# A change to a kernel

A Trainium2 kernel in raw Bass for eight cores. Each change is traced through the code before it is run; then its result is given, and at the end why.

## The inputs

From the reference program:

~~~python
kernel_name = 'mk_dlrm_tower_d1_rec_r8_030a97'
~~~

The reference program's inputs, by name, type and shape, before any split over the cores:

~~~text
dense_ctx: float32 [2048, 16]
ids: int32 [2048, 40]
tbl_0: float32 [12500, 32]
tbl_1: float32 [1250, 32]
tbl_2: float32 [12500, 32]
tbl_3: float32 [125000, 32]
tbl_4: float32 [1000, 32]
tbl_5: float32 [1250, 32]
tbl_6: float32 [12500, 32]
tbl_7: float32 [1250, 32]
tbl_8: float32 [125000, 32]
tbl_9: float32 [1000, 32]
tbl_10: float32 [1000, 32]
tbl_11: float32 [12500, 32]
tbl_12: float32 [1250, 32]
tbl_13: float32 [12500, 32]
tbl_14: float32 [1000, 32]
tbl_15: float32 [1250, 32]
tbl_16: float32 [1000, 32]
tbl_17: float32 [125000, 32]
tbl_18: float32 [12500, 32]
tbl_19: float32 [12500, 32]
tbl_20: float32 [12500, 32]
tbl_21: float32 [1250, 32]
tbl_22: float32 [12500, 32]
tbl_23: float32 [1000, 32]
tbl_24: float32 [1250, 32]
tbl_25: float32 [1250, 32]
tbl_26: float32 [1250, 32]
tbl_27: float32 [1000, 32]
tbl_28: float32 [12500, 32]
tbl_29: float32 [12500, 32]
tbl_30: float32 [12500, 32]
tbl_31: float32 [12500, 32]
tbl_32: float32 [1000, 32]
tbl_33: float32 [1000, 32]
tbl_34: float32 [12500, 32]
tbl_35: float32 [1000, 32]
tbl_36: float32 [12500, 32]
tbl_37: float32 [1250, 32]
tbl_38: float32 [1000, 32]
tbl_39: float32 [1000, 32]
W_top1: float32 [796, 512]
b_top1: float32 [512]
W_top2: float32 [512, 256]
b_top2: float32 [256]
W_top3: float32 [256, 1]
L0_rec_bilinear_matrices: float32 [780, 32, 32]
~~~

## The kernel

This version passes the check below. Parts that the changes do not touch are left out, as marked.

~~~python
from contextlib import ExitStack
import numpy as np
import concourse.bass as bass
from concourse import mybir
F32 = mybir.dt.float32
F32R = mybir.dt.float32r
I32 = mybir.dt.int32
ALU = mybir.AluOpType
ACT = mybir.ActivationFunctionType
AX = mybir.AxisListType
CORES = 8
NF = 40
E = 32
BATCH = 2048
B = BATCH // CORES
P = 128
TILES = B // P
NPAIR = NF * (NF - 1) // 2
DENSE = 16
H1, H2 = 512, 256
DIN = NPAIR + DENSE
BANK = 512
RUN = BANK // E
FAST = 256
M1, M2 = H1 // P, H2 // P
QUADS = P // E
DRING = 3
SRING = 3
TRING = 3
GMAX = 4
STACKS = 4
GROUPS = [(f, 4) for f in range(NF - 4, 0, -4)] + [(2, 2), (0, 2)]
NG = len(GROUPS)
CHUNKS = (16 * E,) * 5 + (64 * E, 51 * E)
NSEL = 5
UNIT = 2 * CHUNKS[0]
UNITS = NSEL * QUADS * CHUNKS[0] // UNIT
CUTS = 4
PIECES = [(c, n * x // cuts, n * (x + 1) // cuts)
          for c, n in enumerate(CHUNKS) for cuts in [1 if c < NSEL else CUTS] for x in range(cuts)]
NP = len(PIECES)
MLP = [("zt", 0)] + [("h1", m) for m in range(M1)] + [("h2", 0), ("y", 0)]
NMLP = len(MLP)
class Region:
    def __init__(self, b, j0=0, nj=0):
        self.b, self.j0, self.nj = b, j0, nj
        self.tail = b is None
        self.ii = [NF - 1] if self.tail else [2 * b, 2 * b + 1]
        self.n = NF // 2 if self.tail else 2 * nj
        self.kind = None
        self.z = self.w = None
        self.block = None
        self.off = None
    def runs(self):
        if self.tail:
            runs = [(NF - 1, a, min(RUN, self.n - a)) for a in range(0, self.n, RUN)]
        else:
            runs = [(i, x * self.nj, self.nj) for x, i in enumerate(self.ii)]
        return [(i, a * E, max(nj * E, FAST)) for i, a, nj in runs]
    def pairs(self):
        if self.tail:
            return [(NF - 1, j) for j in range(0, NF, 2)]
        return [(i, self.j0 + x + k) for x, i in enumerate(self.ii) for k in range(self.nj)]
class Plan:
    D_RUNS = (12, 15, 29, 31, 32)
    TAIL_AT = -11
    LATE_D = 2
    LOAD_AFTER = (-1, 0, -1, -1, 0, 1, -1, 0)
    TWO_SLOTS = 7
    POOL_BLK = (2, 3, 4)
    POOL_LEFT = (16, 16, 16)
    DVE_BLK = (0,)
    ACT_D = ((2,), (1, 2))
    ACT_PAIRS = 3
    URGENT = {"hi_w": -27.5, "lo_w": -11, "unit": 15, "save": 18, "hi": -7, "lo": 0, "tr": -34.5, "stack": -24,
              "mult": 28, "reduce": -36.5, "step": 0.5, "sum": 2, "bsum": -21, "mlp": 18.5, "mlp_save": -1,
              "pre": 13.5, "asum": -2}
    URGENT_LAST = {"hi_w": 32.5, "lo_w": -1, "unit": -5.5, "save": -22, "hi": -23.5, "lo": 2, "tr": -15,
                   "stack": -27.5, "mult": 8.5, "reduce": -4, "step": 2, "sum": 1, "bsum": -21, "mlp": 1,
                   "mlp_save": 6.5, "pre": -11.5, "asum": 3}
    NUDGE = {"step 62": -18, "sum 8 3": 15, "mlp 5 0": 12, "reduce 38": 12, "stack 1 6": 6, "hi 1 9": -6,
             "step 65": 6, "step 59": -3, "sum 7 14": -12, "sum 1 15": 6, "mult 53": -12, "lo_w 7": 6, "sum 3 16": -3}
    LOOK = 220
    ACT_FIXED, DVE_FIXED, SIGNAL, PASS = 60, 69, 350, 100
    GATHER_AT, GATHER = 7250, 1040
    LOAD_AT, LOAD = 4700, 730
    COPY_AT, COPY, COPY_AHEAD = 4510, 740, -11
    ACT_SUM = 214
    WARM = 34000
    def __init__(self):
# ... lines 91 to 122 left out
        self.ns = ns = len(steps)
        self.end = TILES * ns
        self.nblk = len(self.blk_n)
        self.blk_z = [sum(self.blk_n[:k]) for k in range(self.nblk)]
        self.blk_first = [min(s for s, r in enumerate(steps) if r.block == k) for k in range(self.nblk)]
        self.blk_last = [max(s for s, r in enumerate(steps) if r.block == k) for k in range(self.nblk)]
        self.blk_steps = [[s for s, r in enumerate(steps) if r.block == k] for k in range(self.nblk)]
        self.d_steps = [s for s, r in enumerate(steps) if r.kind == "D"]
        self.d_index = {s: k for k, s in enumerate(self.d_steps)}
        self.nd = len(self.d_steps)
        assert all(d < self.nd - self.LATE_D for d in self.ACT_D[-1])
        self.act_no = {g: x + 1 for x, g in enumerate(
            t * ns + self.d_steps[d] for t in range(TILES) for d in sorted(self.ACT_D[t]))}
        self.red_no = {g: x + 1 for x, g in enumerate(
            g for g in range(self.end) if (steps[g % ns].kind == "D" and g not in self.act_no) or
            (g >= (TILES - 1) * ns and steps[g % ns].block in self.DVE_BLK))}
        z = self.zd = sum(self.blk_n)
        late = self.d_steps[self.nd - self.LATE_D:]
# ... lines 141 to 161 left out
        for r in steps:
            for k, pr in enumerate(r.pairs()):
                self.rows[r.z + k] = pr
        self.w_pairs = [pr for r in steps for pr in r.pairs()]
        assert sorted((min(p), max(p)) for p in self.w_pairs) == [(i, j) for i in range(NF) for j in range(i + 1, NF)]
        self.pieces = [(u * UNIT, (u + 1) * UNIT, ("unit", u)) for u in range(UNITS)]
        self.chunk_at, a = [], 0
        for c, n in enumerate(CHUNKS):
            self.chunk_at.append(a)
            if c >= NSEL:
# ... lines 172 to 182 left out
        assert seen == len(self.pieces)
        of = {i: q for q, (f, n) in enumerate(GROUPS) for i in range(f, f + n)}
        self.x_need = [max(of[i] for i in r.ii) for r in steps]
        self.x_first = [min(s for s, r in enumerate(steps) if not r.tail and any(of[i] == q for i in r.ii))
                        for q in range(NG)]
        self.x_last = [max(s for s, r in enumerate(steps) if any(of[i] == q for i in r.ii)) for q in range(NG)]
        self.load_first = {}
        for q in range(NG):
            uses = [s for s, r in enumerate(steps) if any(of[j] == q for _, j in r.pairs())]
            self.load_first.setdefault(min(uses), []).append(q)
        self.rows_left = [E] * (TILES * self.nblk)
        for b, left in zip(self.POOL_BLK, self.POOL_LEFT):
            self.rows_left[self.nblk + b] = left
        for b in self.DVE_BLK:
            self.rows_left[(TILES - 1) * self.nblk + b] = 1
        counts = {"zt": self.kz, "h1": self.kc, "h2": M1 * M2, "y": M2}
        self.mlp_count = [counts[what] for what, _ in MLP]
        self.plan_orders()
    def plan_orders(self):
        steps, ns, nblk, end = self.steps, self.ns, self.nblk, self.end
        U = self.URGENT
        def gathered(t, q):
            f, n = GROUPS[q]
            return self.GATHER_AT + self.GATHER * (t * NF + NF - f)
        loaded = [self.LOAD_AT + self.LOAD * x for x in range(NSEL)]
        at = loaded[-1]
        for x in range(NSEL, NP):
            q = self.LOAD_AFTER[x - NSEL]
            at = max(at, gathered(0, q) if q >= 0 else 0) + self.LOAD
            loaded.append(at)
        done = {}
        copied = {}
        def when(what):
            kind = what[0]
            if kind == "gathered":
                return gathered(*what[1:])
            if kind == "loaded":
                return loaded[what[1]]
# ... lines 221 to 230 left out
            if kind == "added":
                if what not in done:
# ... lines 233 to 237 left out
                    if None in x:
                        return None
                    done[what] = max(x + [gathered(TILES - 1, NG - 1) - 1500]) + 150 + 2.1 * E // 2 * steps[g % ns].n
                return done[what]
            return done.get(what)
        self.pool_steps = [(TILES - 1) * ns + s for b in self.POOL_BLK for s in self.blk_steps[b]]
        def act(n):
            return n / 1.2 + self.ACT_FIXED
        def dve(n):
            return n / 0.96 + self.DVE_FIXED
        need = [(min(s for s, w in enumerate(self.w_need) if ("unit", u) in w)) for u in range(UNITS)]
        need_w = [need[PIECES[x][0] * (UNITS // NSEL)] if x < NSEL else
                  min(s for s, w in enumerate(self.w_need) if ("copy", PIECES[x][0], 0) in w) - self.COPY_AHEAD
                  for x in range(NP)]
        kinds = {}
        def add(kind, what, engines, waits, urgency, t=0):
            lead = (self.URGENT_LAST if t else U)[kind] + self.NUDGE.get(" ".join(map(str, what)), 0)
            kinds.setdefault(kind, []).append((what, engines, waits, urgency + lead))
        for x, (c, lo, hi) in enumerate(PIECES):
            add("hi_w", ("hi_w", x), {"act": act(hi - lo) + 40}, [("loaded", x)], need_w[x])
            add("lo_w", ("lo_w", x), {"dve": dve(hi - lo)}, [("hi_w", x)], need_w[x])
        for u in range(UNITS):
            add("unit", ("unit", u), {"pe": 4 * 216}, [("lo_w", u // (UNITS // NSEL))], need[u])
            add("save", ("save", u), {"act": act(UNIT), "dve": dve(UNIT)}, [("unit", u)], need[u])
        for t in range(TILES):
            for q, (f, n) in enumerate(GROUPS):
                g, k = t * ns + self.x_first[q], t * NG + q
                old = [("tr",) + divmod(k - SRING, NG)] if k >= SRING else []
                add("hi", ("hi", t, q), {"act": act(n * E) + 40}, [("gathered", t, q)] + old, g, t)
                add("lo", ("lo", t, q), {"dve": dve(n * E)}, [("hi", t, q)], g, t)
                free = [("unit", UNITS - 1)] if f < 2 * QUADS and not t else []
# ... lines 269 to 272 left out
        def summed(g):
            if g not in self.act_no:
                return ("reduce", g)
            n = steps[g % ns].n
            return ("asum", g, (n - 1) // self.ACT_PAIRS * self.ACT_PAIRS)
        for g in range(end):
# ... lines 279 to 285 left out
            if r.kind == "D":
# ... lines 287 to 289 left out
                else:
                    waits += [("lo_w", x) for x in range(NSEL)]
            elif s == self.blk_first[r.block]:
                k = t * nblk + r.block
                if k == 1:
                    waits.append(("copied", NSEL, QUADS - 1))
                elif k > 1:
                    waits.append(("sum", k - 2, self.rows_left[k - 2] - 1))
            add("mult", ("mult", g), {"dve": dve(r.n * E)}, waits, g, t)
# ... lines 299 to 301 left out
            if g in self.red_no:
                add("reduce", ("reduce", g), {"dve": dve(r.n * E)}, [("mult", g)], g, t)
        for k in range(TILES * nblk - 1):
            t, b = divmod(k, nblk)
            rows = self.rows_left[k]
            by = (k + 2) // nblk * ns + self.blk_first[(k + 2) % nblk] if k + 2 < TILES * nblk else end
            for e in range(rows):
                last = t * ns + self.blk_last[b]
# ... lines 310 to 313 left out
            add("bsum", ("bsum", k), {"act": act(P)}, [("sum", k, rows - 1)], by, t)
        for x, (what, m) in enumerate(MLP):
            g = ns + U["mlp"] * (x + 1) / len(MLP)
            for c in range(self.mlp_count[x]):
# ... lines 318 to 327 left out
        for c in range(nblk - 1):
            add("pre", ("pre", c), {"pe": 2 * M1 * self.PASS}, [("bsum", (TILES - 1) * nblk + c)], end + c)
        free = {"act": 4700, "dve": 1000, "pe": 5000}
        self.order = {e: [] for e in free}
        self.slot, self.before = {}, {}
# ... lines 333 to 337 left out
        def slot_of(what):
            best = None
            for x in slots:
                t = 0 if used[x] is None else when(("save" if used[x][0] == "unit" else "mult", used[x][1]))
                if t is not None and (best is None or t < best[0]):
                    best = (t, x)
            return best
        while any(head[k] < len(v) for k, v in kinds.items()):
            found = {}
            for kind, work in kinds.items():
# ... lines 348 to 356 left out
                else:
                    if kind in ("unit", "step"):
# ... lines 359 to 361 left out
                        ready = max(ready, best[0])
                    if kind == "tr" or (kind == "mlp" and what[2] == 0):
                        if side_stage is not None:
                            continue
# ... lines 366 to 388 left out
            head[kind] += 1
            if kind in ("unit", "step"):
                if what == ("step", end - self.TWO_SLOTS):
                    mine = slot_of(what)[1]
                    self.free_slot = min((x for x in slots if x != mine), key=lambda x: used[x][1])
                    self.free_after = used[self.free_slot][1]
                    slots.remove(self.free_slot)
                x = slot_of(what)[1]
                self.slot[what], self.before[what] = x, used[x]
                used[x] = what
            if kind == "tr":
                side = ("stack",) + what[1:]
            if kind == "mlp":
                x, c = what[1:]
                side, side_stage = ("mlp_save", x), (None if c == self.mlp_count[x] - 1 else x)
def build_tower(nc, args, out, plan):
    steps, ns, nd, nblk = plan.steps, plan.ns, plan.nd, plan.nblk
    kc, kz = plan.kc, plan.kz
    ndmax = max(r.n for r in steps if r.kind == "D")
    tables = [args[f"tbl_{f}"] for f in range(NF)]
    ids, dense = args["ids"], args["dense_ctx"]
    out_rows = out.rearrange("(t b) o -> t (o b)", b=P)
    last = TILES - 1
    with ExitStack() as ctx:
        def sb(name, shape, dt=F32):
            return ctx.enter_context(nc.sbuf_tensor(name, shape, dt))
        def psum(name, shape, dt=F32):
            return ctx.enter_context(nc.psum_tensor(name, shape, dt))
        def sem(name):
            return ctx.enter_context(nc.semaphore(name))
        w_stack = sb("w_stack", [P, NPAIR * E], F32R)
        x_stack = sb("x_stack", [P, (NF + GMAX) * P], F32R)
        prod_blk = [sb(f"prod_blk{k}", [P, E * P]) for k in range(2)]
        prod_d = sb("prod_d", [P, DRING, ndmax * E])
        emb = [sb(f"emb{t}", [P, NF * E]) for t in range(TILES)]
        split = sb("split", [P, SRING, GMAX, 2, E])
        idx = [sb(f"idx{t}", [P, NF], I32) for t in range(TILES)]
        z = [sb(f"z{t}", [P, plan.nz]) for t in range(TILES)]
        zt = [sb(f"zt{t}", [P, kc, P]) for t in range(TILES)]
        h1t = sb("h1t", [P, M1, P])
        h2t = sb("h2t", [P, M2, P])
        y_row = [sb(f"y_row{t}", [1, P]) for t in range(TILES)]
        w1 = sb("w1", [P, kc, H1])
        w2 = sb("w2", [P, M1, H2])
        w3 = sb("w3", [P, M2])
        b1 = sb("b1", [P, M1])
        b2 = sb("b2", [P, M2])
        ident = sb("ident", [P, P])
        t_ps = psum("t_ps", [P, TRING, 2 * BANK])
        side_ps = psum("side_ps", [P, BANK])
        sum_ps = psum("sum_ps", [P, BANK])[:, 0:P]
        sel_zero = sem("sel_zero")
        sel_ready = sem("sel_ready")
        piece_in = [sem(f"piece_in{x}") for x in range(NP)]
        piece_hi = [sem(f"piece_hi{x}") for x in range(NP)]
        piece_split = [sem(f"piece_split{x}") for x in range(NP)]
        unit_made = sem("unit_made")
        unit_saved = [sem(f"unit_saved{u}") for u in range(UNITS)]
        copied = {c: [sem(f"copied{c}_{q}") for q in range(QUADS)] for c in range(NSEL, len(CHUNKS))}
        ident_in = sem("ident_in")
        w1_in = sem("w1_in")
        consts_in = sem("consts_in")
        idx_in = [sem(f"idx_in{t}") for t in range(TILES)]
        dense_in = sem("dense_in")
        gathered = [[sem(f"gathered{t}_{q}") for q in range(NG)] for t in range(TILES)]
        hi_done = sem("hi_done")
        lo_done = sem("lo_done")
        stack_tr = sem("stack_tr")
        stack_ready = sem("stack_ready")
        t_ready = sem("t_ready")
        prod_done = sem("prod_done")
        dsum_done = sem("dsum_done")
        bsum_done = sem("bsum_done")
        bsum_saved = sem("bsum_saved")
        mlp_done = sem("mlp_done")
        mlp_saved = sem("mlp_saved")
        z_end_tr = sem("z_end_tr")
        z_end_saved = sem("z_end_saved")
        h1_end_done = sem("h1_end_done")
        h1_end_act = sem("h1_end_act")
        h1_end_dve = sem("h1_end_dve")
        h2_end_done = sem("h2_end_done")
        h2_end_act = sem("h2_end_act")
        h2_end_dve = sem("h2_end_dve")
        act_summed = sem("act_summed")
        pool_added = sem("pool_added")
        pool_summed = sem("pool_summed")
        y_end_done = sem("y_end_done")
        y_end_saved = sem("y_end_saved")
        y_stored = sem("y_stored")
        raw, hi_part, lo_part = [], [], []
        spare = [prod_d[:].rearrange("p k n -> p (k n)"), emb[last][:, :]]
        n = CHUNKS[0]
        room = [(a, k) for a in spare for k in range(a.shape[1] // n)]
        tail = plan.chunk_at[-1]
        assert len(room) >= NSEL and tail + 2 * NSEL * n <= NPAIR * E
        for c in range(NSEL):
            a, k = room[c]
            raw.append(a[:, k * n:(k + 1) * n])
            hi_part.append(w_stack[:, tail + 2 * c * n:tail + (2 * c + 1) * n])
            lo_part.append(w_stack[:, tail + (2 * c + 1) * n:tail + (2 * c + 2) * n])
        for c, a in ((NSEL, prod_blk[1][:, :]), (NSEL + 1, w1[:].rearrange("p k n -> p (k n)"))):
            n = CHUNKS[c]
            raw.append(a[:, 0:n])
            lo_part.append(a[:, 0:n].bitcast(F32R))
            hi_part.append(a[:, n:2 * n].bitcast(F32R))
        sel = x_stack[:, 0:2 * QUADS * P].rearrange("p (q h m) -> p q h m", h=2, m=P)
        def rows_of(t, q):
            f, n = GROUPS[q]
            return emb[t][:, f * E:(f + n) * E].rearrange("p (f e) -> p f e", e=E)
        def split_of(t, q):
            return split[:, (t * NG + q) % SRING, 0:GROUPS[q][1], :, :]
        def pairs_of(r, t, slot):
            if r.tail:
                xj = emb[t][:, :].rearrange("p (b two e) -> p b two e", two=2, e=E)[:, :, 0, :]
                return t_ps[:, slot, 0:r.n * E].rearrange("p (n e) -> p n e", e=E), xj
            w = emb[t][:, r.j0 * E:(r.j0 + r.nj) * E]
            xj = bass.AP(w.tensor, w.offset, [list(w.ap[0]), [E, 2], [E, r.nj], [1, E]])
            tv = t_ps[:, slot, :].rearrange("p (two n e) -> p two n e", two=2, e=E)
            return tv[:, :, 0:r.nj, :], xj
        def blk_view(k):
            return prod_blk[k % 2][:, :].rearrange("p (e n) -> p e n", n=P)
        def blk_z(k):
            b = k - last * nblk
            return emb[0][:, b * P:b * P + plan.blk_n[b]]
        def x_col(i, t):
            return (i + (GMAX if i >= NF - GMAX and t == 1 else 0)) * P
        h1_end = [t_ps[:, plan.free_slot, x * BANK:x * BANK + M1 // 2 * P] for x in range(2)]
        busy = [x for x in range(TRING) if x != plan.free_slot]
        h2_end = [t_ps[:, busy[0], x * BANK:x * BANK + P] for x in range(M2)]
        y_end = t_ps[0:1, busy[1], 0:P]
        block = ctx.enter_context(nc.Block())
        @block.sync
        def _(sp):
            def load_piece(x):
                c, a, b = PIECES[x]
                sp.dma_start(raw[c][:, a:b], args[f"w_chunk{c}"][:, a:b]).then_inc(piece_in[x], 16)
            def copy_chunk(c):
                for x, (of, _, _) in enumerate(PIECES):
                    if of == c:
                        sp.wait_ge(piece_split[x], 1)
                n = CHUNKS[c]
                for q in range(QUADS):
                    col = plan.chunk_at[c] + q * n
                    for quad in range(QUADS):
                        part = hi_part[c] if quad < QUADS // 2 else lo_part[c]
                        sp.dma_start(w_stack[quad * E:(quad + 1) * E, col:col + n].bitcast(F32),
                                     part[q * E:(q + 1) * E, :].bitcast(F32)).then_inc(copied[c][q], 16)
            sp.dma_start(idx[0][:, :], ids[0:P, :]).then_inc(idx_in[0], 16)
            for x in range(NSEL):
                load_piece(x)
            sp.dma_start(idx[1][:, :], ids[P:2 * P, :]).then_inc(idx_in[1], 16)
            for x in range(NSEL, NP):
                q = plan.LOAD_AFTER[x - NSEL]
                if q >= 0:
                    sp.wait_ge(gathered[0][q], 16 * GROUPS[q][1])
                load_piece(x)
            copy_chunk(NSEL)
            sp.wait_ge(unit_made, UNITS)
            copy_chunk(NSEL + 1)
            zc = plan.z_dense - plan.zd
            for t in range(TILES):
                sp.dma_start(z[t][:, zc:zc + DENSE], dense[t * P:(t + 1) * P, :]).then_inc(dense_in, 16)
            for q in range(QUADS):
                sp.wait_ge(copied[NSEL + 1][q], 16 * QUADS)
            for c, (a, m) in enumerate(plan.kchunks):
                sp.dma_start(w1[0:m, c, :], args["w1"][a:a + m, :]).then_inc(w1_in, 16)
            sp.dma_start(w2[:, :, :], args["W_top2"].rearrange("(k p) n -> p k n", p=P)).then_inc(consts_in, 16)
            sp.dma_start(w3[:, :], args["w3"]).then_inc(consts_in, 16)
            sp.dma_start(b1[:, :], args["b1"]).then_inc(consts_in, 16)
            sp.dma_start(b2[:, :], args["b2"]).then_inc(consts_in, 16)
        @block.gpsimd
        def _(pool):
            for t in range(TILES):
                pool.wait_ge(idx_in[t], 16)
                if t == last:
                    for c in range(NSEL):
                        pool.wait_ge(piece_split[c], 1)
                for q, (f0, n) in enumerate(GROUPS):
                    for f in range(f0 + n - 1, f0 - 1, -1):
                        pool.indirect_dma_start(
                            out=emb[t][:, f * E:(f + 1) * E], out_offset=None, in_=tables[f],
                            in_offset=bass.IndirectOffsetOnAxis(ap=idx[t][:, f:f + 1], axis=0),
                        ).then_inc(gathered[t][q], 16)
            adds = 0
            for b, left in zip(plan.POOL_BLK, plan.POOL_LEFT):
                blk = blk_view(last * nblk + b)
                for x in range(0, len(plan.blk_steps[b]), 2):
                    some = plan.blk_steps[b][x:x + 2]
                    h, mine = E // 2, {}
                    while h >= left:
                        for s in some:
                            a, n = steps[s].off, steps[s].n
                            if h == E // 2:
                                pool.wait_ge(prod_done, last * ns + s + 1)
                            else:
                                pool.wait_ge(pool_added, mine[s])
                            m = pool.tensor_tensor(blk[:, 0:h, a:a + n], blk[:, 0:h, a:a + n],
                                                   blk[:, h:2 * h, a:a + n], ALU.add)
                            if h == left:
                                m.then_inc(pool_summed, 1)
                            else:
                                m.then_inc(pool_added, 1)
                                adds += 1
                                mine[s] = adds
                        h //= 2
        @block.scalar
        def _(act):
            act.dma_start(ident[:, :], args["ident"]).then_inc(ident_in, 16)
            act.wait_ge(ident_in, 16)
            act.wait_ge(sel_zero, 1)
            of_quad = ident[:, :].rearrange("p (q m) -> p q m", m=E).unsqueeze(2).broadcast_to([P, QUADS, 2, E])
            for h in range(2):
                act.copy(sel[:, :, h, h * 64:h * 64 + 64].rearrange("p q (two m) -> p q two m", two=2),
                         of_quad).then_inc(sel_ready, 1)
            for what, *n in plan.order["act"]:
                if what == "hi_w":
                    x, = n
                    c, a, b = PIECES[x]
                    act.wait_ge(piece_in[x], 16)
                    act.copy(hi_part[c][:, a:b], raw[c][:, a:b]).then_inc(piece_hi[x], 1)
                elif what == "save":
                    u, = n
                    act.wait_ge(unit_made, u + 1)
                    act.copy(w_stack[:, u * UNIT:(u + 1) * UNIT],
                             t_ps[:, plan.slot["unit", u], 0:UNIT]).then_inc(unit_saved[u], 1)
                elif what == "hi":
                    t, q = n
                    k = t * NG + q
                    act.wait_ge(gathered[t][q], 16 * GROUPS[q][1])
                    if k >= SRING:
                        act.wait_ge(stack_tr, k - SRING + 1)
                    act.copy(split_of(t, q)[:, :, 0, :].bitcast(F32R), rows_of(t, q)).then_inc(hi_done, 1)
                elif what == "stack":
                    t, q = n
                    act.wait_ge(stack_tr, t * NG + q + 1)
                    f, fields = GROUPS[q]
                    a = x_col(f, t)
                    stacks = x_stack[:, a:a + fields * P].rearrange("k (f two b) -> k f two b", two=2, b=P)
                    for odd in range(2):
                        for half in range(2):
                            act.copy(stacks[64 * half:64 * half + 64, :, odd, :],
                                     side_ps[64 * odd:64 * odd + 64, 0:fields // 2 * P].rearrange(
                                         "k (f b) -> k f b", b=P)).then_inc(stack_ready, 1)
                elif what == "bsum":
                    k, = n
                    act.wait_ge(bsum_done, k + 1)
                    rows = plan.blk_n[k % nblk]
                    act.copy(zt[k // nblk][0:rows, k % nblk, :], sum_ps[0:rows, :]).then_inc(bsum_saved, 1)
                elif what == "asum":
                    g, lo = n
                    t, s = divmod(g, ns)
                    r = steps[s]
                    act.wait_ge(prod_done, g + 1)
                    for x in range(lo, min(r.n, lo + plan.ACT_PAIRS)):
                        pair = prod_d[:, (t * nd + plan.d_index[s]) % DRING, x * E:(x + 1) * E]
                        row = r.z - plan.zd + x
                        i = act.activation(pair, pair, ACT.Copy, accum_out=z[t][:, row:row + 1])
                    if x == r.n - 1:
                        i.then_inc(act_summed, 1)
                else:
                    x, = n
                    stage, m = MLP[x]
                    act.wait_ge(mlp_done, x + 1)
                    if stage == "zt":
                        for c in range(nblk, kc):
                            rows = plan.kchunks[c][1]
                            i = act.copy(zt[0][0:rows, c, :], side_ps[0:rows, (c - nblk) * P:(c - nblk + 1) * P])
                    elif stage == "h1":
                        i = act.activation(h1t[:, m, :], side_ps[:, 0:P], ACT.Relu, bias=b1[:, m:m + 1])
                    elif stage == "h2":
                        for m in range(M2):
                            i = act.activation(h2t[:, m, :], side_ps[:, m * P:(m + 1) * P], ACT.Relu,
                                               bias=b2[:, m:m + 1])
                    else:
                        i = act.copy(y_row[0][:, :], side_ps[0:1, 0:P])
                    i.then_inc(mlp_saved, 1)
                    if stage == "y":
                        act.wait_ge(mlp_saved, NMLP)
                        act.dma_start(out_rows[0:1, :], y_row[0][:, :]).then_inc(y_stored, 16)
            def save_z(c):
                rows = plan.kchunks[c][1]
                act.wait_ge(z_end_tr, c - nblk + 1)
                act.copy(zt[last][0:rows, c, :],
                         side_ps[0:rows, (c - nblk) * P:(c - nblk + 1) * P]).then_inc(z_end_saved, 1)
            save_z(nblk)
            act.wait_ge(bsum_done, TILES * nblk)
            n = plan.blk_n[nblk - 1]
            act.copy(zt[last][0:n, nblk - 1, :], sum_ps[0:n, :]).then_inc(bsum_saved, 1)
            save_z(nblk + 1)
            act.wait_ge(h1_end_done, 1)
            for m in range(M1 // 2):
                act.activation(h1t[:, m, :], h1_end[0][:, m * P:(m + 1) * P], ACT.Relu,
                               bias=b1[:, m:m + 1]).then_inc(h1_end_act, 1)
            act.wait_ge(h2_end_done, 1)
            act.activation(h2t[:, 0, :], h2_end[0], ACT.Relu, bias=b2[:, 0:1]).then_inc(h2_end_act, 1)
            act.wait_ge(y_end_done, 1)
            act.copy(y_row[last][:, :], y_end).then_inc(y_end_saved, 1)
            act.wait_ge(y_end_saved, 1)
            act.dma_start(out_rows[last:last + 1, :], y_row[last][:, :]).then_inc(y_stored, 16)
            act.wait_ge(y_stored, 16 * TILES)
        @block.vector
        def _(dve):
            dve.memset(sel.bitcast(F32), 0.0).then_inc(sel_zero, 1)
            def reduce(g):
                t, b = divmod(g, ns)
                r = steps[b]
                dve.wait_ge(prod_done, g + 1)
                if r.kind == "P":
                    k = t * nblk + r.block
                    part = prod_blk[k % 2][:, r.off * E:(r.off + r.n) * E].rearrange("p (n e) -> p n e", e=E)
                    dve.tensor_reduce(blk_z(k)[:, r.off:r.off + r.n], part, AX.X, ALU.add).then_inc(dsum_done, 1)
                    return
                k = plan.d_index[b]
                dve.tensor_reduce(z[t][:, r.z - plan.zd:r.z - plan.zd + r.n],
                                  prod_d[:, (t * nd + k) % DRING, 0:r.n * E].rearrange("p (n e) -> p n e", e=E),
                                  AX.X, ALU.add).then_inc(dsum_done, 1)
            for what, *n in plan.order["dve"]:
                if what == "lo_w":
                    x, = n
                    c, a, b = PIECES[x]
                    dve.wait_ge(piece_hi[x], 1)
                    dve.tensor_tensor(lo_part[c][:, a:b], raw[c][:, a:b], hi_part[c][:, a:b].bitcast(F32),
                                      ALU.subtract).then_inc(piece_split[x], 1)
                elif what == "save":
                    u, = n
                    dve.wait_ge(unit_made, u + 1)
                    dve.tensor_copy(w_stack[:, u * UNIT:(u + 1) * UNIT],
                                    t_ps[:, plan.slot["unit", u], 0:UNIT]).then_inc(unit_saved[u], 1)
                elif what == "lo":
                    t, q = n
                    dve.wait_ge(gathered[t][q], 16 * GROUPS[q][1])
                    dve.wait_ge(hi_done, t * NG + q + 1)
                    part = split_of(t, q)
                    dve.tensor_tensor(part[:, :, 1, :], rows_of(t, q), part[:, :, 0, :],
                                      ALU.subtract).then_inc(lo_done, 1)
                elif what == "reduce":
                    reduce(n[0])
                else:
                    g, = n
                    t, s = divmod(g, ns)
                    r = steps[s]
                    for q in plan.load_first.get(s, []):
                        dve.wait_ge(gathered[t][q], 16 * GROUPS[q][1])
                    dve.wait_ge(t_ready, g + 1)
                    tv, xj = pairs_of(r, t, plan.slot["step", g])
                    if r.kind == "P":
                        k = t * nblk + r.block
                        if s == plan.blk_first[r.block]:
                            if k == 1:
                                for q in range(QUADS):
                                    dve.wait_ge(copied[NSEL][q], 16 * QUADS)
                            elif k > 1:
                                dve.wait_ge(bsum_done, k - 1)
                        if g in plan.red_no:
                            dst = prod_blk[k % 2][:, r.off * E:(r.off + r.n) * E].rearrange(
                                "p (two n e) -> p two n e", two=2, e=E)
                        else:
                            dst = blk_view(k)[:, :, r.off:r.off + r.n].rearrange("p e (two n) -> p two n e", two=2)
                    else:
                        k = t * nd + plan.d_index[s]
                        if k == 0:
                            for c in range(NSEL):
                                dve.wait_ge(piece_split[c], 1)
                        if k >= DRING:
                            before, d = divmod(k - DRING, nd)
                            before = before * ns + plan.d_steps[d]
                            if before in plan.act_no:
                                dve.wait_ge(act_summed, plan.act_no[before])
                            else:
                                dve.wait_ge(dsum_done, plan.red_no[before])
                        dst = prod_d[:, k % DRING, 0:r.n * E]
                        if r.tail:
                            dst = dst.rearrange("p (n e) -> p n e", e=E)
                        else:
                            dst = dst.rearrange("p (two n e) -> p two n e", two=2, e=E)
                    dve.tensor_tensor(dst, tv, xj, ALU.mult).then_inc(prod_done, 1)
            dve.wait_ge(h1_end_done, 2)
            for m in range(M1 // 2, M1):
                dve.tensor_scalar(h1t[:, m, :], h1_end[1][:, (m - M1 // 2) * P:(m - M1 // 2 + 1) * P],
                                  b1[:, m:m + 1], 0.0, ALU.add, ALU.max).then_inc(h1_end_dve, 1)
            dve.wait_ge(h2_end_done, 2)
            dve.tensor_scalar(h2t[:, 1, :], h2_end[1], b2[:, 1:2], 0.0, ALU.add, ALU.max).then_inc(h2_end_dve, 1)
        @block.tensor
        def _(pe):
            pe.wait_ge(ident_in, 16)
            def sum_block(k, lo, hi):
                n = plan.blk_n[k % nblk]
                left = plan.rows_left[k]
                done = k // nblk * ns + plan.blk_last[k % nblk]
                if lo == 0:
                    if done in plan.red_no:
                        pe.wait_ge(dsum_done, plan.red_no[done])
                    elif left < E:
                        pe.wait_ge(pool_summed, sum(len(plan.blk_steps[x]) for x in plan.POOL_BLK if x <= k - nblk))
                    pe.wait_ge(prod_done, done + 1)
                    if k:
                        pe.wait_ge(bsum_saved, k)
                for e in range(lo, hi):
                    part = blk_z(k) if done in plan.red_no else blk_view(k)[:, e, 0:n]
                    m = pe.matmul(sum_ps[0:n, :], part, ident[:, :],
                                  start=(e == 0), stop=(e == left - 1), is_transpose=True)
                if hi == left:
                    m.then_inc(bsum_done, 1)
            def layer1_end(x, c):
                n = plan.kchunks[c][1]
                first, stop = x * M1 // 2, (x + 1) * M1 // 2
                for m in range(first, stop):
                    i = pe.matmul(h1_end[x][:, (m - first) * P:(m - first + 1) * P], w1[0:n, c, m * P:(m + 1) * P],
                                  zt[last][0:n, c, :], start=(c == 0 and m == first),
                                  stop=(c == kc - 1 and m == stop - 1))
                return i
            def wait_slot(what):
                if plan.before[what]:
                    kind, n = plan.before[what]
                    if kind == "unit":
                        pe.wait_ge(unit_saved[n], 1)
                    else:
                        pe.wait_ge(prod_done, n + 1)
            pe.wait_ge(sel_ready, 2)
            groups = stages = 0
            for what, *n in plan.order["pe"]:
                if what == "unit":
# ... lines 812 to 820 left out
                    m.then_inc(unit_made, 1)
                elif what == "tr":
                    t, q = n
                    pe.wait_ge(lo_done, t * NG + q + 1)
                    if groups:
                        pe.wait_ge(stack_ready, STACKS * groups)
                    if stages:
                        pe.wait_ge(mlp_saved, stages)
                    part = split_of(t, q)
                    for f in range(GROUPS[q][1] // 2):
                        m = pe.matmul(side_ps[:, f * P:(f + 1) * P],
                                      part[:, 2 * f:2 * f + 2, :, :].rearrange("p f h e -> p (f h e)"), ident[:, :],
                                      start=True, stop=True, is_transpose=True)
                    m.then_inc(stack_tr, 1)
                    groups += 1
                elif what == "step":
                    g, = n
                    t, s = divmod(g, ns)
                    r = steps[s]
                    if t == 0:
                        for kind, *w in plan.w_need[s]:
                            if kind == "unit":
                                pe.wait_ge(unit_saved[w[0]], 1)
                            else:
                                pe.wait_ge(copied[w[0]][w[1]], 16 * QUADS)
                    pe.wait_ge(stack_ready, STACKS * (t * NG + plan.x_need[s] + 1))
                    wait_slot(("step", g))
                    for x, (i, a, cols) in enumerate(r.runs()):
                        m = pe.matmul(t_ps[:, plan.slot["step", g], x * BANK:x * BANK + cols],
                                      x_stack[:, x_col(i, t):x_col(i, t) + P],
                                      w_stack[:, r.w * E + a:r.w * E + a + cols], start=True, stop=True)
                    m.then_inc(t_ready, 1)
                elif what == "sum":
                    k, e = n
                    sum_block(k, e, e + 1)
                elif what == "mlp":
                    x, c = n
                    stage, j = MLP[x]
                    if c == 0:
# ... lines 860 to 862 left out
                        if stage == "zt":
                            pe.wait_ge(dsum_done, sum(y < ns for y in plan.red_no))
                            if plan.ACT_D[0]:
                                pe.wait_ge(act_summed, len(plan.ACT_D[0]))
                            pe.wait_ge(dense_in, 16 * TILES)
                        if (stage, j) == ("h1", 0):
                            pe.wait_ge(w1_in, 16 * kc)
# ... lines 870 to 872 left out
                    if stage == "zt":
                        a, rows = plan.kchunks[nblk + c]
                        i = pe.matmul(side_ps[0:rows, c * P:(c + 1) * P], z[0][:, a - plan.zd:a - plan.zd + rows],
                                      ident[:, :], start=True, stop=True, is_transpose=True)
                    elif stage == "h1":
                        rows = plan.kchunks[c][1]
                        i = pe.matmul(side_ps[:, 0:P], w1[0:rows, c, j * P:(j + 1) * P],
                                      zt[0][0:rows, c, :], start=(c == 0), stop=(c == kc - 1))
                    elif stage == "h2":
                        m, k = divmod(c, M1)
                        i = pe.matmul(side_ps[:, m * P:(m + 1) * P], w2[:, k, m * P:(m + 1) * P],
# ... lines 884 to 895 left out
            def turn_z(c):
                a, n = plan.kchunks[c]
                pe.matmul(side_ps[0:n, (c - nblk) * P:(c - nblk + 1) * P], z[last][:, a - plan.zd:a - plan.zd + n],
                          ident[:, :], start=True, stop=True, is_transpose=True).then_inc(z_end_tr, 1)
            pe.wait_ge(mlp_saved, NMLP)
            pe.wait_ge(stack_ready, STACKS * TILES * NG)
            pe.wait_ge(dsum_done, sum(y < last * ns + plan.d_steps[nd - plan.LATE_D] for y in plan.red_no))
            if plan.act_no:
                pe.wait_ge(act_summed, len(plan.act_no))
            turn_z(nblk)
            sum_block(TILES * nblk - 1, 0, plan.rows_left[TILES * nblk - 1])
            pe.wait_ge(z_end_saved, 1)
            for x in range(2):
                layer1_end(x, nblk)
            pe.wait_ge(dsum_done, plan.red_no[last * ns + plan.d_steps[nd - 1]])
            turn_z(nblk + 1)
            pe.wait_ge(bsum_saved, TILES * nblk)
            for x in range(2):
                layer1_end(x, nblk - 1)
            pe.wait_ge(z_end_saved, 2)
            for x in range(2):
                layer1_end(x, nblk + 1).then_inc(h1_end_done, 1)
            pe.wait_ge(prod_done, TILES * ns)
            for k in range(M1):
                if k < M1 // 2:
# ... lines 921 to 932 left out
def kernel(**inputs):
# ... lines 934 to 936 left out
    def number(i, j):
        i, j = min(i, j), max(i, j)
        return i * (2 * NF - i - 1) // 2 + (j - i - 1)
# ... lines 940 to 942 left out
    w_bil = w_bil.transpose(1, 0, 2).reshape(E, NPAIR * E)
    w1_rows = [NPAIR + k - plan.z_dense if r is None else number(*r) for k, r in enumerate(plan.rows)]
    host = {
        "dense_ctx": np.asarray(inputs["dense_ctx"]),
# ... lines 947 to 953 left out
    }
    for c, n in enumerate(CHUNKS):
        a = plan.chunk_at[c]
        host[f"w_chunk{c}"] = w_bil[:, a:a + QUADS * n].reshape(E, QUADS, n).transpose(1, 0, 2).reshape(P, n)
# ... lines 958 to 962 left out
    for name, a in host.items():
# ... lines 964 to 966 left out
        args[name] = nc.dram_tensor(f"in_{name}", shape, mybir.dt.from_np(a.dtype), kind="ExternalInput").ap()
    out = nc.dram_tensor("out_y", (B, 1), F32, kind="ExternalOutput").ap()
# ... lines 969 to 978 left out
~~~

## The check

Each version is built for the chip and then run in the instruction-level simulator with its race detector on. The run must end, and the outputs must be finite and agree with the reference within bounds. A version can fail by a data race, a semaphore race, a deadlock, NaN or inf, wrong values, a read of memory that it has not written, or a refusal by the build. The simulator fills memory that was never written with NaN and refuses most reads of bytes that still belong to an earlier tile.

## Change 1, to the kernel above

~~~diff
--- before.py
+++ after.py
@@ -565,7 +565,12 @@
                     for c in range(NSEL):
                         pool.wait_ge(piece_split[c], 1)
                 for q, (f0, n) in enumerate(GROUPS):
-                    for f in range(f0 + n - 1, f0 - 1, -1):
+                    for x, f in enumerate(range(f0 + n - 1, f0 - 1, -1)):
+                        if x >= 2:
+                            pool.wait_ge(gathered[t][q], 16 * (x - 1))
+                        elif t or q:
+                            before_t, before_q = (t, q - 1) if q else (t - 1, NG - 1)
+                            pool.wait_ge(gathered[before_t][before_q], 16 * (GROUPS[before_q][1] - 1 + x))
                         pool.indirect_dma_start(
                             out=emb[t][:, f * E:(f + 1) * E], out_offset=None, in_=tables[f],
                             in_offset=bass.IndirectOffsetOnAxis(ap=idx[t][:, f:f + 1], axis=0),
~~~

### Trace

1. The diff has one hunk, in the `pool` block's gather loop. The inner loop gets a counter `x` beside `f`, with the same field order. Before each `indirect_dma_start` comes a new wait by the GpSimd queue. For `x >= 2` it is on `gathered[t][q]` at `16 * (x - 1)`. For `x` of 0 or 1 it is on the preceding group's semaphore at `16 * (n_before - 1 + x)`, skipped for the very first group. No buffer, bank, shape, destination slice or increment changes.

2. Group table. `GROUPS` is `[(f, 4) for f in range(NF - 4, 0, -4)] + [(2, 2), (0, 2)]`. The range gives f = 36, 32, ..., 4, which is nine groups of four, and then two groups of two, so NG = 11 and 36 + 2 + 2 = 40 fields. Each `gathered[t][q]` gets one +16 per field, ending at 64 for a four-field group and 32 for a two-field group.

3. First trip, t = 0, q = 0, fields 39, 38, 37, 36. At x = 0 and x = 1 `elif t or q` is false, so two gathers go out with no wait between them. At x = 2 the wait is `gathered[0][0] >= 16`, and at x = 3 it is `>= 32`, after three issues.
 Next group, q = 1: x = 0 waits `gathered[0][0] >= 16 * (4 - 1 + 0) = 48`, and x = 1 waits for 64.
 Middle trip, q = 9 (n = 2): x = 0 waits `gathered[t][8] >= 48`, x = 1 waits for 64, and no x reaches 2. For q = 10 the two waits are 16 and 32 on `gathered[t][9]`.
 Turn, t = 1, q = 0: `before_t, before_q` is (0, 10), with waits of 16 and 32.
 The last trip, t = 1, q = 10, waits 16 and 32 on `gathered[1][9]`. All indices are in range.

4. Can the queue block for ever? Each wait asks for at most what gathers already issued will deliver: 16 of 32 at x = 2, 32 of 48 at x = 3, 48 of 64 and then 64 of 64 in the next group. Those DMAs need only idx, the tables and emb, none of which waits on a later Pool instruction. `idx_in[t]` and, at t = 1, `piece_split[c]` are waited on before the group loop, as before. The first five `load_piece` calls on SP precede its `gathered[0][q]` waits, so `piece_split` does not come to depend on gathers of t = 1. No cycle appears.

5. Does each new wait name definite increments? At x = 2 of q = 0, the gathers of fields 39 and 38 are both in flight, and both carry `.then_inc(gathered[t][q], 16)` on the same semaphore. The value 16 can come from field 39 complete, from field 38 complete, or from a mixture of their engines' +1 writes.
 Does issuing from one queue order them? The Trainium skill's DMA page says it does not: a later descriptor's completion does not establish that an earlier one's write has finished, and nothing orders DMAs across the 16 engines. It also warns that two in-flight DMAs sharing one semaphore let a wait for a partial multiple of 16 pass before the earlier DMA has landed, and asks for one semaphore per in-flight slot.
 Nothing closes this: between the two issues of q = 0 there is no wait at all.

6. The later partial waits have the same form. At x = 3, passing 16 has shown only that increments totalling 16 arrived; up to three gathers remain candidates for 32. At the next group's x = 0, 48 can be met by any three of four. For the two-field groups, 16 of 32 is ambiguous as well. Only the x = 1 waits, for 64 or 32, demand every increment.

7. Do the printed older waits share this ambiguity? The consumers use `16 * GROUPS[q][1]`, the full total, which needs every gather. `copied` is awaited at `16 * QUADS`, `w1_in` at `16 * kc` and `dense_in` at `16 * TILES`, all full totals. `idx_in` has one semaphore per load. The new partial waits are thus a new kind of wait on a shared DMA semaphore.

8. Does the ambiguity spoil data? No printed access relies on which gather landed first. Each gather writes its own `emb[t][:, f * E:(f + 1) * E]`, and all readers await the full count. The added waits only delay issue, so wrong values or a data race do not follow.

9. Weighing. Deadlock, bounds and data all close. The fault is in the waits themselves: `gathered[0][0] >= 16` with two unordered +16 increments outstanding can be met by different increments on any schedule, and it is the first added wait reached. The forecast is a semaphore race reported there. The remaining doubt is whether the detector treats same-queue gathers as ordered.

Verdict before the run: it fails with a semaphore race (chance of passing: 12 in 100).

### Result

The version failed with a semaphore race.

~~~text
SemaphoreRace: Pool (I-140) waits for semaphore $166 gathered0_0 >= 16, which can be met by Pool (I-134) (incremented it to 16) and also by Pool (I-137) (incremented it to 32): on hardware the wait may pass after either.
~~~

## Trying a fix

Step 5 found this: I-134 and I-137 are the two gathers outstanding when I-140 waits for `gathered0_0 >= 16`. Step 6 covers the same slip in later waits. A repair can cap gathers at two in flight while waiting only for totals of everything issued; waiting per pair needs no additional semaphore.

~~~diff
--- before.py
+++ after.py
@@ -567,9 +567,9 @@
                 for q, (f0, n) in enumerate(GROUPS):
                     for x, f in enumerate(range(f0 + n - 1, f0 - 1, -1)):
-                        if x >= 2:
-                            pool.wait_ge(gathered[t][q], 16 * (x - 1))
-                        elif t or q:
+                        if x and x % 2 == 0:
+                            pool.wait_ge(gathered[t][q], 16 * x)
+                        elif x == 0 and (t or q):
                             before_t, before_q = (t, q - 1) if q else (t - 1, NG - 1)
-                            pool.wait_ge(gathered[before_t][before_q], 16 * (GROUPS[before_q][1] - 1 + x))
+                            pool.wait_ge(gathered[before_t][before_q], 16 * GROUPS[before_q][1])
                         pool.indirect_dma_start(
                             out=emb[t][:, f * E:(f + 1) * E], out_offset=None, in_=tables[f],
~~~

At x = 2 exactly two gathers have been issued on the semaphore, and the wait asks for 32. At x = 0 it asks for the preceding group's whole 64 or 32. No other increment can meet either wait, and later gathers are issued after it. At most two gathers stay in flight. Every count is already issued, so no deadlock follows. The remaining risk is a timing-dependent fault elsewhere that the first report hid. Chance of passing: 94 in 100.

The patched version passed the check.

The run confirms the forecast; no second fault showed, and the patched version was not run on a chip. The patch cures the race and keeps the cap of two gathers in flight. It gives up the sliding window: both gathers of a pair must land before the next pair is issued, so the first gather of a pair no longer overlaps the gather before it. The one hunk mends both kinds of partial wait.

## Why change 1 failed

With DMAs that share one semaphore, an increment that a wait did not count is safe only when it is ordered after the wait or after the increments that the wait counted. The second gather's completion is neither. The message names the two increments that can meet the wait, and the Trainium skill's DMA page says that gathers from one queue are not ordered in completion. Before the change the gather loop had no such wait, and the printed readers asked for `16 * GROUPS[q][1]`. On a chip an early pass would only loosen the pacing.

The trace in hindsight. The forecast was right, by the true cause, and step 5 decided it. One phrase there is too wide: "between the two issues of q = 0 there is no wait at all". That holds for t = 0. At t = 1, x = 1 waits `gathered[0][10] >= 32` between them, which still does not order the two gathers.

The other counts recompute: 48 then 64 after a four-field group, 16 then 32 after a two-field one. The result settles step 9's doubt: the increments of these two same-queue gathers are not treated as ordered. Step 6's other partial waits were not reported separately; the patched version has none of them left. Step 4's remark on `piece_split` leans on engine orders whose planning is partly left out.

To carry over. When a throttle is added over DMAs that share one semaphore, check that each wait's value equals everything issued on that semaphore so far, or that every increment it leaves out is ordered after the ones it counts. With several DMAs in flight, a partial multiple of 16 does not name the oldest one, even on one queue.
